# Adjacency tiles split in half-tile pieces over four buffers, with the final tile loaded and multiplied chunk by chunk

A Trainium2 kernel in raw Bass, reviewed for correctness before it was run.

## The reference

~~~python
import numpy as np
import jax
import jax.numpy as jnp
def _softmax(x, axis=-1):
    return jax.nn.softmax(x, axis=axis)
def _gelu(x):
    return jax.nn.gelu(x, approximate=True)
def _silu(x):
    return jax.nn.silu(x)
def _sigmoid(x):
    return jax.nn.sigmoid(x)
def _layernorm(x, axis=-1, eps=1e-05):
    m = jnp.mean(x, axis=axis, keepdims=True)
    v = jnp.var(x, axis=axis, keepdims=True)
    return (x - m) / jnp.sqrt(v + eps)
def _scatter_add(tgt, idx, src, axis=0):
    return tgt.at[idx].add(src)
def _segment_sum(src, seg, n):
    return jax.ops.segment_sum(src, seg, n)
kernel_name = 'mk_adj_resnorm_d1_adj_r2_853fbe'
def setup_inputs(seed: int=0):
    np.random.seed(seed)
    _w = jnp.asarray
    def _rec_inputs():
        import jax
        import jax.numpy as jnp
        _gk = jax.random.key(seed)
        x = -0.000929 + 1 * jax.random.normal(jax.random.fold_in(_gk, 1), (8192, 64), jnp.float32)
        _a = jax.random.bernoulli(jax.random.fold_in(_gk, 2), 0.00195312, (8192, 8192))
        _a = jnp.logical_or(_a, jnp.swapaxes(_a, -1, -2))
        _a = jnp.logical_or(_a, jnp.eye(8192, dtype=bool))
        _af = _a.astype(jnp.float32)
        _af = _af * jax.random.uniform(jax.random.fold_in(_gk, 3), (8192, 8192), jnp.float32, 0.05, 1)
        adj = _af
        return (x, adj)
    x, adj = _rec_inputs()
    def _L0_gnn_setup():
        import jax, jax.numpy as jnp
        import numpy as np
        P_DROP = 0.1
        key = jax.random.key(seed)
        k1, k2, k3 = jax.random.split(key, 3)
        N, D = (8192, 64)
        x = jax.random.normal(k1, (N, D), dtype=jnp.float32)
        adj = jax.random.uniform(k2, (N, N), dtype=jnp.float32)
        u = jax.random.uniform(k3, (N, D), dtype=jnp.float32)
        return {'x': x, 'adj': adj, 'u': u}
    _L0_gnn_all = _L0_gnn_setup()
    _L0_gnn_in = {k: v for k, v in _L0_gnn_all.items() if k in ('u',)}
    del _L0_gnn_all
    return {'x': x, 'adj': adj, 'L0_gnn_u': _L0_gnn_in['u']}
def reference(x, adj, L0_gnn_u):
    import jax
    import jax.numpy as jnp
    def _L0_gnn_ref(x, adj, u):
        import jax, jax.numpy as jnp
        import numpy as np
        P_DROP = 0.1
        keep = (u >= P_DROP).astype(x.dtype)
        x_drop = x * keep / (1.0 - P_DROP)
        return jnp.matmul(adj, x_drop)
    x = _layernorm(x + _L0_gnn_ref(x, adj, L0_gnn_u), axis=-1)
    return x
_drawn_inputs = setup_inputs
def setup_inputs(seed=0):
    import zlib
    import numpy as np
    out = dict(_drawn_inputs(seed))
    spreads = {}
    factors = {}
    for name, (base, spread) in spreads.items():
        noise = np.random.default_rng([zlib.crc32(name.encode()), seed]).standard_normal(out[name].shape)
        drawn = base * np.exp(spread * noise) if base else spread * noise
        out[name] = jnp.asarray(drawn.astype(out[name].dtype))
    for name, factor in factors.items():
        out[name] = (out[name] * factor).astype(out[name].dtype)
    return out
~~~

## The kernel before

This version passed the check below.

~~~python
from contextlib import ExitStack
import concourse.bass as bass
from concourse import mybir
P = 128
N = 8192
D = 64
CHUNKS = N // P
BLOCK = 1024
BLOCKS = N // BLOCK
CHUNKS_PER_BLOCK = BLOCK // P
BANK = 512
HALVES = BLOCK // BANK
K_PER_TILE = 4
TILE = K_PER_TILE * BLOCK
TILES = CHUNKS // K_PER_TILE
SLOTS = 4
SPLITS = 2
GROUPS = TILES // SLOTS
DMA = 16
P_DROP = 0.1
EPS = 1e-5
def dropout_matmul_layernorm(nc, x, u, adj, out):
    fp32 = mybir.dt.float32
    fp32r = mybir.dt.float32r
    ALU = mybir.AluOpType
    ACT = mybir.ActivationFunctionType
    AX = mybir.AxisListType
    x_dram = x.rearrange("(p c) d -> p (c d)", p=P)
    u_dram = u.rearrange("(p c) d -> p (c d)", p=P)
    out_dram = out.rearrange("(p c) d -> p (c d)", p=P)
    out_cols = CHUNKS_PER_BLOCK * D
    with ExitStack() as ctx:
        def sbuf(name, shape, dt=fp32):
            return ctx.enter_context(nc.sbuf_tensor(name, shape, dt))
        def psum(name, shape):
            return ctx.enter_context(nc.psum_tensor(name, shape, fp32))
        def semaphore(name):
            return ctx.enter_context(nc.semaphore(name))
        x_sb = sbuf("x_sb", [P, CHUNKS, D])
        dropped = sbuf("dropped", [P, CHUNKS, D])
        weights = sbuf("weights", [P, CHUNKS, 2 * D], fp32r)
        raw = sbuf("raw", [P, SLOTS, TILE])
        high = sbuf("high", [P, SPLITS, TILE], fp32r)
        low = sbuf("low", [P, SPLITS, TILE], fp32r)
        join = sbuf("join", [P, D])
        sums = sbuf("sums", [P, BLOCK])
        rows = sbuf("rows", [P, CHUNKS_PER_BLOCK, D])
        stats = sbuf("stats", [P, CHUNKS_PER_BLOCK, 6])
        mean = sbuf("mean", [P, CHUNKS_PER_BLOCK])
        apart = sbuf("apart", [P, CHUNKS_PER_BLOCK])
        squares = sbuf("squares", [P, CHUNKS_PER_BLOCK])
        between = sbuf("between", [P, CHUNKS_PER_BLOCK])
        var_eps = sbuf("var_eps", [P, CHUNKS_PER_BLOCK])
        std = sbuf("std", [P, CHUNKS_PER_BLOCK])
        rstd = sbuf("rstd", [P, CHUNKS_PER_BLOCK])
        centred = sbuf("centred", [P, CHUNKS_PER_BLOCK, D])
        normed = sbuf("normed", [P, CHUNKS_PER_BLOCK, D])
        acc = psum("acc", [P, BLOCK])
        turned = psum("turned", [P, CHUNKS_PER_BLOCK, D])
        x_loaded = semaphore("x_loaded")
        u_loaded = semaphore("u_loaded")
        raw_loaded = [semaphore(f"raw_loaded{s}") for s in range(SLOTS)]
        drop_scaled = semaphore("drop_scaled")
        x_dropped = semaphore("x_dropped")
        weights_high = semaphore("weights_high")
        weights_ready = semaphore("weights_ready")
        join_zeroed = semaphore("join_zeroed")
        join_half = semaphore("join_half")
        join_ready = semaphore("join_ready")
        high_ready = semaphore("high_ready")
        low_ready = semaphore("low_ready")
        tile_multiplied = semaphore("tile_multiplied")
        sums_ready = semaphore("sums_ready")
        block_turned = semaphore("block_turned")
        rows_ready = semaphore("rows_ready")
        stats_ready = semaphore("stats_ready")
        halves_joined = semaphore("halves_joined")
        moments_ready = semaphore("moments_ready")
        var_ready = semaphore("var_ready")
        std_ready = semaphore("std_ready")
        rstd_ready = semaphore("rstd_ready")
        centred_ready = semaphore("centred_ready")
        normed_ready = semaphore("normed_ready")
        out_stored = semaphore("out_stored")
        block = ctx.enter_context(nc.Block())
        @block.sync
        def _(sp):
            sp.dma_start(dropped[:, :, :], u_dram).then_inc(u_loaded, DMA)
            sp.dma_start(x_sb[:, :, :], x_dram).then_inc(x_loaded, DMA)
            for s in range(SLOTS):
                sp.dma_start(raw[:, s, :], adj[s]).then_inc(raw_loaded[s], DMA)
            with sp.Fori(1, BLOCKS * GROUPS) as g:
                for s in range(SLOTS):
                    sp.wait_ge(low_ready, (g - 1) * SLOTS + s + 1)
                    sp.dma_start(raw[:, s, :], adj[g * SLOTS + s]).then_inc(raw_loaded[s], DMA)
        @block.gpsimd
        def _(pool):
            nc.gpsimd.memset(join[:, :], 0.0).then_inc(join_zeroed, 1)
            pool.wait_ge(join_zeroed, 1)
            nc.gpsimd.affine_select(out=join[:, :], in_=join[:, :], compare_op=ALU.not_equal, fill=1.0,
                                    base=0, pattern=[[-1, D]], channel_multiplier=1).then_inc(join_half, 1)
            pool.wait_ge(join_half, 1)
            nc.gpsimd.affine_select(out=join[:, :], in_=join[:, :], compare_op=ALU.not_equal, fill=1.0,
                                    base=-D, pattern=[[-1, D]], channel_multiplier=1).then_inc(join_ready, 1)
            def finish(b, first):
                pool.wait_ge(moments_ready, b + 1)
                nc.gpsimd.tensor_tensor(
                    centred[:, :, :], rows[:, :, :],
                    mean[:, :].unsqueeze(2).broadcast_to([P, CHUNKS_PER_BLOCK, D]),
                    ALU.subtract).then_inc(centred_ready, 1)
                pool.wait_ge(centred_ready, b + 1)
                pool.wait_ge(rstd_ready, b + 1)
                if not first:
                    pool.wait_ge(out_stored, b * DMA)
                nc.gpsimd.tensor_tensor(
                    normed[:, :, :], centred[:, :, :],
                    rstd[:, :].unsqueeze(2).broadcast_to([P, CHUNKS_PER_BLOCK, D]),
                    ALU.mult).then_inc(normed_ready, 1)
                pool.wait_ge(normed_ready, b + 1)
                pool.dma_start(out_dram[:, bass.ds(b * out_cols, out_cols)],
                               normed[:, :, :]).then_inc(out_stored, DMA)
            finish(0, True)
            with pool.Fori(1, BLOCKS) as b:
                finish(b, False)
            pool.wait_ge(out_stored, BLOCKS * DMA)
        @block.scalar
        def _(act):
            act.wait_ge(x_dropped, 1)
            nc.scalar.copy(weights[:, :, 0:D], dropped[:, :, :]).then_inc(weights_high, 1)
            def split_high(b, g, s, after_multiply=True):
                t = b * TILES + g * SLOTS + s
                act.wait_ge(raw_loaded[s], (b * GROUPS + g + 1) * DMA)
                if after_multiply:
                    act.wait_ge(tile_multiplied, t - SPLITS + 1)
                nc.scalar.copy(high[:, s % SPLITS, :], raw[:, s, :]).then_inc(high_ready, 1)
            def take_sums(b, first=False):
                act.wait_ge(tile_multiplied, (b + 1) * TILES)
                nc.scalar.copy(sums[:, :], acc[:, :]).then_inc(sums_ready, 1)
            def deviation(b):
                act.wait_ge(var_ready, b + 1)
                nc.scalar.activation(std[:, :], var_eps[:, :], ACT.Sqrt).then_inc(std_ready, 1)
            for s in range(SLOTS):
                split_high(0, 0, s, s >= SPLITS)
            with act.Fori(0, BLOCKS - 1) as b:
                with act.Fori(1, GROUPS) as g:
                    for s in range(SLOTS):
                        split_high(b, g, s)
                split_high(b + 1, 0, 0)
                take_sums(b)
                for s in range(1, SLOTS):
                    split_high(b + 1, 0, s)
                deviation(b)
            with act.Fori(1, GROUPS) as g:
                for s in range(SLOTS):
                    split_high(BLOCKS - 1, g, s)
            take_sums(BLOCKS - 1)
            deviation(BLOCKS - 1)
        @block.vector
        def _(dve):
            dve.wait_ge(u_loaded, DMA)
            nc.vector.tensor_scalar(dropped[:, :, :], dropped[:, :, :], P_DROP, 1.0 / (1.0 - P_DROP),
                                    ALU.is_ge, ALU.mult).then_inc(drop_scaled, 1)
            dve.wait_ge(drop_scaled, 1)
            dve.wait_ge(x_loaded, DMA)
            nc.vector.tensor_tensor(dropped[:, :, :], dropped[:, :, :], x_sb[:, :, :],
                                    ALU.mult).then_inc(x_dropped, 1)
            dve.wait_ge(weights_high, 1)
            nc.vector.tensor_tensor(weights[:, :, D:2 * D], dropped[:, :, :],
                                    weights[:, :, 0:D].bitcast(fp32),
                                    ALU.subtract).then_inc(weights_ready, 1)
            def split_low(b, g, s):
                t = b * TILES + g * SLOTS + s
                dve.wait_ge(high_ready, t + 1)
                nc.vector.tensor_tensor(low[:, s % SPLITS, :], raw[:, s, :],
                                        high[:, s % SPLITS, :].bitcast(fp32),
                                        ALU.subtract).then_inc(low_ready, 1)
            def statistics(b, first):
                dve.wait_ge(block_turned, b + 1)
                if first is False:
                    dve.wait_ge(normed_ready, b)
                nc.vector.tensor_tensor(
                    rows[:, :, :], turned[:, :, :],
                    x_sb[:, bass.ds(b * CHUNKS_PER_BLOCK, CHUNKS_PER_BLOCK), :],
                    ALU.add).then_inc(rows_ready, 1)
                dve.wait_ge(rows_ready, b + 1)
                for c in range(CHUNKS_PER_BLOCK):
                    last = nc.vector.bn_stats(stats[:, c, :], rows[:, c, :])
                last.then_inc(stats_ready, 1)
                dve.wait_ge(stats_ready, b + 1)
                nc.vector.tensor_tensor(mean[:, :], stats[:, :, 1], stats[:, :, 4], ALU.add)
                nc.vector.tensor_tensor(apart[:, :], stats[:, :, 1], stats[:, :, 4],
                                        ALU.subtract)
                nc.vector.tensor_tensor(squares[:, :], stats[:, :, 2], stats[:, :, 5],
                                        ALU.add).then_inc(halves_joined, 1)
                dve.wait_ge(halves_joined, b + 1)
                nc.vector.scalar_tensor_tensor(between[:, :], apart[:, :], 0.25, apart[:, :],
                                               ALU.mult, ALU.mult)
                nc.vector.tensor_scalar(squares[:, :], squares[:, :], 1.0 / D, EPS,
                                        ALU.mult, ALU.add)
                nc.vector.tensor_scalar(mean[:, :], mean[:, :], 0.5, None,
                                        ALU.mult).then_inc(moments_ready, 1)
                dve.wait_ge(moments_ready, b + 1)
                nc.vector.tensor_tensor(var_eps[:, :], squares[:, :], between[:, :],
                                        ALU.add).then_inc(var_ready, 1)
            def reciprocal(b):
                dve.wait_ge(std_ready, b + 1)
                nc.vector.reciprocal(rstd[:, :], std[:, :]).then_inc(rstd_ready, 1)
            for s in range(SLOTS):
                split_low(0, 0, s)
            def middle_block(b, first):
                with dve.Fori(1, GROUPS) as g:
                    for s in range(SLOTS):
                        split_low(b, g, s)
                for s in range(SLOTS - 1):
                    split_low(b + 1, 0, s)
                statistics(b, first)
                split_low(b + 1, 0, SLOTS - 1)
                reciprocal(b)
            middle_block(0, True)
            with dve.Fori(1, BLOCKS - 1) as b:
                middle_block(b, False)
            with dve.Fori(1, GROUPS) as g:
                for s in range(SLOTS):
                    split_low(BLOCKS - 1, g, s)
            statistics(BLOCKS - 1, False)
            reciprocal(BLOCKS - 1)
        @block.tensor
        def _(pe):
            def multiply(b, t):
                pe.wait_ge(low_ready, b * TILES + t + 1)
                for j in range(K_PER_TILE):
                    k = t * K_PER_TILE + j
                    for part in (high, low):
                        for h in range(HALVES):
                            cols = slice(h * BANK, (h + 1) * BANK)
                            src = slice(j * BLOCK + h * BANK, j * BLOCK + (h + 1) * BANK)
                            last = nc.tensor.matmul(
                                acc[:, cols], weights[:, k, :], part[:, t % SPLITS, src],
                                start=(k == 0 and part is high),
                                stop=(k == CHUNKS - 1 and part is low))
                last.then_inc(tile_multiplied, 1)
            def turn(b):
                for c in range(CHUNKS_PER_BLOCK):
                    last = nc.tensor.matmul(turned[:, c, :], sums[:, c * P:(c + 1) * P], join[:, :],
                                            start=True, stop=True)
                last.then_inc(block_turned, 1)
            pe.wait_ge(weights_ready, 1)
            multiply(0, 0)
            def middle_block(b):
                for t in range(1, TILES):
                    multiply(b, t)
                pe.wait_ge(sums_ready, b + 1)
                multiply(b + 1, 0)
                turn(b)
            pe.wait_ge(join_ready, 1)
            with pe.Fori(0, BLOCKS - 1) as b:
                middle_block(b)
            for t in range(1, TILES):
                multiply(BLOCKS - 1, t)
            pe.wait_ge(sums_ready, BLOCKS)
            turn(BLOCKS - 1)
def kernel(x, adj, L0_gnn_u):
    import numpy as np
    import concourse.bacc as bacc
    from concourse.bass_utils import run_bass_kernel_spmd
    tiles = np.asarray(adj).reshape(P, BLOCKS, CHUNKS_PER_BLOCK, P, TILES, K_PER_TILE)
    tiles = tiles.transpose(1, 4, 3, 5, 2, 0).reshape(BLOCKS * TILES, P, TILE)
    arrays = {
        "x_dram": np.ascontiguousarray(x),
        "u_dram": np.ascontiguousarray(L0_gnn_u),
        "adj_dram": np.ascontiguousarray(tiles),
    }
    nc = bacc.Bacc("TRN2", target_bir_lowering=False, num_devices=1)
    fp32 = mybir.dt.float32
    args = [nc.dram_tensor(name, a.shape, fp32, kind="ExternalInput").ap() for name, a in arrays.items()]
    out = nc.dram_tensor("out_dram", (N, D), fp32, kind="ExternalOutput").ap()
    dropout_matmul_layernorm(nc, *args, out)
    got = run_bass_kernel_spmd(nc, [arrays], core_ids=[0])
    return got.results[0]["out_dram"]
~~~

## The change

The high/low split of each adjacency tile now works on pieces of two K chunks in place of four, over four buffers that take the same SBUF, so ACT, DVE and PE hand work on at a finer grain. The final tile is loaded by four separate DMAs, each with its own semaphore, and is split and multiplied one chunk at a time to shorten the tail after the last load. Arithmetic and accumulation order are meant to stay the same.

~~~diff
--- before.py
+++ after.py
@@ -13,9 +13,13 @@
 K_PER_TILE = 4
 TILE = K_PER_TILE * BLOCK
 TILES = CHUNKS // K_PER_TILE
 SLOTS = 4
-SPLITS = 2
+K_PER_PIECE = 2
+PIECES = K_PER_TILE // K_PER_PIECE
+PIECE = K_PER_PIECE * BLOCK
+SPLITS = 4
+LAST = BLOCKS * TILES - 1
 GROUPS = TILES // SLOTS
 DMA = 16
 P_DROP = 0.1
 EPS = 1e-5
@@ -39,10 +43,10 @@
         x_sb = sbuf("x_sb", [P, CHUNKS, D])
         dropped = sbuf("dropped", [P, CHUNKS, D])
         weights = sbuf("weights", [P, CHUNKS, 2 * D], fp32r)
         raw = sbuf("raw", [P, SLOTS, TILE])
-        high = sbuf("high", [P, SPLITS, TILE], fp32r)
-        low = sbuf("low", [P, SPLITS, TILE], fp32r)
+        high = sbuf("high", [P, SPLITS, PIECE], fp32r)
+        low = sbuf("low", [P, SPLITS, PIECE], fp32r)
         join = sbuf("join", [P, D])
         sums = sbuf("sums", [P, BLOCK])
         rows = sbuf("rows", [P, CHUNKS_PER_BLOCK, D])
         stats = sbuf("stats", [P, CHUNKS_PER_BLOCK, 6])
@@ -59,8 +63,9 @@
         turned = psum("turned", [P, CHUNKS_PER_BLOCK, D])
         x_loaded = semaphore("x_loaded")
         u_loaded = semaphore("u_loaded")
         raw_loaded = [semaphore(f"raw_loaded{s}") for s in range(SLOTS)]
+        last_loaded = [semaphore(f"last_loaded{j}") for j in range(K_PER_TILE)]
         drop_scaled = semaphore("drop_scaled")
         x_dropped = semaphore("x_dropped")
         weights_high = semaphore("weights_high")
         weights_ready = semaphore("weights_ready")
@@ -68,9 +73,9 @@
         join_half = semaphore("join_half")
         join_ready = semaphore("join_ready")
         high_ready = semaphore("high_ready")
         low_ready = semaphore("low_ready")
-        tile_multiplied = semaphore("tile_multiplied")
+        multiplied = semaphore("multiplied")
         sums_ready = semaphore("sums_ready")
         block_turned = semaphore("block_turned")
         rows_ready = semaphore("rows_ready")
         stats_ready = semaphore("stats_ready")
@@ -82,18 +87,30 @@
         centred_ready = semaphore("centred_ready")
         normed_ready = semaphore("normed_ready")
         out_stored = semaphore("out_stored")
         block = ctx.enter_context(nc.Block())
+        def last_place(j):
+            buffer = (LAST * PIECES + j // K_PER_PIECE) % SPLITS
+            start = j % K_PER_PIECE * BLOCK
+            return buffer, slice(start, start + BLOCK)
         @block.sync
         def _(sp):
             sp.dma_start(dropped[:, :, :], u_dram).then_inc(u_loaded, DMA)
             sp.dma_start(x_sb[:, :, :], x_dram).then_inc(x_loaded, DMA)
             for s in range(SLOTS):
                 sp.dma_start(raw[:, s, :], adj[s]).then_inc(raw_loaded[s], DMA)
-            with sp.Fori(1, BLOCKS * GROUPS) as g:
+            def load(g, s):
+                sp.wait_ge(low_ready, ((g - 1) * SLOTS + s + 1) * PIECES)
+                sp.dma_start(raw[:, s, :], adj[g * SLOTS + s]).then_inc(raw_loaded[s], DMA)
+            with sp.Fori(1, BLOCKS * GROUPS - 1) as g:
                 for s in range(SLOTS):
-                    sp.wait_ge(low_ready, (g - 1) * SLOTS + s + 1)
-                    sp.dma_start(raw[:, s, :], adj[g * SLOTS + s]).then_inc(raw_loaded[s], DMA)
+                    load(g, s)
+            for s in range(SLOTS - 1):
+                load(BLOCKS * GROUPS - 1, s)
+            sp.wait_ge(low_ready, (LAST - SLOTS + 1) * PIECES)
+            for j in range(K_PER_TILE):
+                chunk = slice(j * BLOCK, (j + 1) * BLOCK)
+                sp.dma_start(raw[:, SLOTS - 1, chunk], adj[LAST][:, chunk]).then_inc(last_loaded[j], DMA)
         @block.gpsimd
         def _(pool):
             nc.gpsimd.memset(join[:, :], 0.0).then_inc(join_zeroed, 1)
             pool.wait_ge(join_zeroed, 1)
@@ -126,35 +143,47 @@
         @block.scalar
         def _(act):
             act.wait_ge(x_dropped, 1)
             nc.scalar.copy(weights[:, :, 0:D], dropped[:, :, :]).then_inc(weights_high, 1)
-            def split_high(b, g, s, after_multiply=True):
-                t = b * TILES + g * SLOTS + s
+            def split_high(b, g, s, first=False):
                 act.wait_ge(raw_loaded[s], (b * GROUPS + g + 1) * DMA)
-                if after_multiply:
-                    act.wait_ge(tile_multiplied, t - SPLITS + 1)
-                nc.scalar.copy(high[:, s % SPLITS, :], raw[:, s, :]).then_inc(high_ready, 1)
-            def take_sums(b, first=False):
-                act.wait_ge(tile_multiplied, (b + 1) * TILES)
+                for i in range(PIECES):
+                    q = s * PIECES + i
+                    if not (first and q < SPLITS):
+                        act.wait_ge(multiplied, (b * TILES + g * SLOTS) * PIECES + q - SPLITS + 1)
+                    nc.scalar.copy(high[:, q % SPLITS, :],
+                                   raw[:, s, i * PIECE:(i + 1) * PIECE]).then_inc(high_ready, 1)
+            def split_last_high():
+                for j in range(K_PER_TILE):
+                    buffer, chunk = last_place(j)
+                    act.wait_ge(last_loaded[j], DMA)
+                    act.wait_ge(multiplied, LAST * PIECES + j // K_PER_PIECE - SPLITS + 1)
+                    nc.scalar.copy(high[:, buffer, chunk],
+                                   raw[:, SLOTS - 1, j * BLOCK:(j + 1) * BLOCK]).then_inc(high_ready, 1)
+            def take_sums(b, count):
+                act.wait_ge(multiplied, count)
                 nc.scalar.copy(sums[:, :], acc[:, :]).then_inc(sums_ready, 1)
             def deviation(b):
                 act.wait_ge(var_ready, b + 1)
                 nc.scalar.activation(std[:, :], var_eps[:, :], ACT.Sqrt).then_inc(std_ready, 1)
             for s in range(SLOTS):
-                split_high(0, 0, s, s >= SPLITS)
+                split_high(0, 0, s, True)
             with act.Fori(0, BLOCKS - 1) as b:
                 with act.Fori(1, GROUPS) as g:
                     for s in range(SLOTS):
                         split_high(b, g, s)
                 split_high(b + 1, 0, 0)
-                take_sums(b)
+                take_sums(b, (b + 1) * TILES * PIECES)
                 for s in range(1, SLOTS):
                     split_high(b + 1, 0, s)
                 deviation(b)
-            with act.Fori(1, GROUPS) as g:
+            with act.Fori(1, GROUPS - 1) as g:
                 for s in range(SLOTS):
                     split_high(BLOCKS - 1, g, s)
-            take_sums(BLOCKS - 1)
+            for s in range(SLOTS - 1):
+                split_high(BLOCKS - 1, GROUPS - 1, s)
+            split_last_high()
+            take_sums(BLOCKS - 1, LAST * PIECES + K_PER_TILE)
             deviation(BLOCKS - 1)
         @block.vector
         def _(dve):
             dve.wait_ge(u_loaded, DMA)
@@ -168,13 +197,22 @@
             nc.vector.tensor_tensor(weights[:, :, D:2 * D], dropped[:, :, :],
                                     weights[:, :, 0:D].bitcast(fp32),
                                     ALU.subtract).then_inc(weights_ready, 1)
             def split_low(b, g, s):
-                t = b * TILES + g * SLOTS + s
-                dve.wait_ge(high_ready, t + 1)
-                nc.vector.tensor_tensor(low[:, s % SPLITS, :], raw[:, s, :],
-                                        high[:, s % SPLITS, :].bitcast(fp32),
-                                        ALU.subtract).then_inc(low_ready, 1)
+                for i in range(PIECES):
+                    q = s * PIECES + i
+                    dve.wait_ge(high_ready, (b * TILES + g * SLOTS) * PIECES + q + 1)
+                    nc.vector.tensor_tensor(low[:, q % SPLITS, :], raw[:, s, i * PIECE:(i + 1) * PIECE],
+                                            high[:, q % SPLITS, :].bitcast(fp32),
+                                            ALU.subtract).then_inc(low_ready, 1)
+            def split_last_low():
+                for j in range(K_PER_TILE):
+                    buffer, chunk = last_place(j)
+                    dve.wait_ge(high_ready, LAST * PIECES + j + 1)
+                    nc.vector.tensor_tensor(low[:, buffer, chunk],
+                                            raw[:, SLOTS - 1, j * BLOCK:(j + 1) * BLOCK],
+                                            high[:, buffer, chunk].bitcast(fp32),
+                                            ALU.subtract).then_inc(low_ready, 1)
             def statistics(b, first):
                 dve.wait_ge(block_turned, b + 1)
                 if first is False:
                     dve.wait_ge(normed_ready, b)
@@ -218,28 +256,38 @@
                 reciprocal(b)
             middle_block(0, True)
             with dve.Fori(1, BLOCKS - 1) as b:
                 middle_block(b, False)
-            with dve.Fori(1, GROUPS) as g:
+            with dve.Fori(1, GROUPS - 1) as g:
                 for s in range(SLOTS):
                     split_low(BLOCKS - 1, g, s)
+            for s in range(SLOTS - 1):
+                split_low(BLOCKS - 1, GROUPS - 1, s)
+            split_last_low()
             statistics(BLOCKS - 1, False)
             reciprocal(BLOCKS - 1)
         @block.tensor
         def _(pe):
+            def multiply_chunk(k, buffer, start):
+                for part in (high, low):
+                    for h in range(HALVES):
+                        last = nc.tensor.matmul(
+                            acc[:, h * BANK:(h + 1) * BANK], weights[:, k, :],
+                            part[:, buffer, start + h * BANK:start + (h + 1) * BANK],
+                            start=(k == 0 and part is high), stop=(k == CHUNKS - 1 and part is low))
+                return last
             def multiply(b, t):
-                pe.wait_ge(low_ready, b * TILES + t + 1)
+                for i in range(PIECES):
+                    q = t * PIECES + i
+                    pe.wait_ge(low_ready, b * TILES * PIECES + q + 1)
+                    for j in range(K_PER_PIECE):
+                        last = multiply_chunk(q * K_PER_PIECE + j, q % SPLITS, j * BLOCK)
+                    last.then_inc(multiplied, 1)
+            def multiply_last():
                 for j in range(K_PER_TILE):
-                    k = t * K_PER_TILE + j
-                    for part in (high, low):
-                        for h in range(HALVES):
-                            cols = slice(h * BANK, (h + 1) * BANK)
-                            src = slice(j * BLOCK + h * BANK, j * BLOCK + (h + 1) * BANK)
-                            last = nc.tensor.matmul(
-                                acc[:, cols], weights[:, k, :], part[:, t % SPLITS, src],
-                                start=(k == 0 and part is high),
-                                stop=(k == CHUNKS - 1 and part is low))
-                last.then_inc(tile_multiplied, 1)
+                    buffer, chunk = last_place(j)
+                    pe.wait_ge(low_ready, LAST * PIECES + j + 1)
+                    multiply_chunk(CHUNKS - K_PER_TILE + j, buffer, chunk.start).then_inc(multiplied, 1)
             def turn(b):
                 for c in range(CHUNKS_PER_BLOCK):
                     last = nc.tensor.matmul(turned[:, c, :], sums[:, c * P:(c + 1) * P], join[:, :],
                                             start=True, stop=True)
@@ -254,10 +302,11 @@
                 turn(b)
             pe.wait_ge(join_ready, 1)
             with pe.Fori(0, BLOCKS - 1) as b:
                 middle_block(b)
-            for t in range(1, TILES):
+            for t in range(1, TILES - 1):
                 multiply(BLOCKS - 1, t)
+            multiply_last()
             pe.wait_ge(sums_ready, BLOCKS)
             turn(BLOCKS - 1)
 def kernel(x, adj, L0_gnn_u):
     import numpy as np
~~~

## The check

The check is the build for the chip, then a run in the instruction-level simulator with its race detector on. The run must end, and the outputs must be finite and agree with the reference within bounds. The ways it can end:

A. it passes
B. a data race: two accesses to the same memory (SBUF, PSUM or DRAM) that nothing orders, a PSUM bank conflict among them
C. a semaphore race: a wait that different increments can meet, or an increment or clear that is not ordered with a wait and can change what the wait sees
D. deadlock or hang: instructions wait on each other for ever, whether the build finds the cycle, the simulator stops, or the run times out
E. NaN or inf turns up in an output or on the way
F. wrong values: finite, but they differ from the reference by more than the check allows
G. a read of memory that was never written or still holds another tile's data, or an access out of bounds
H. the build refuses the kernel: no space, an operand or instruction that the hardware rules do not allow, or a check of the builder such as low-precision accumulation
I. the chip stops the program with an error

## The review, before the run

Constants: `PIECES`=2, `PIECE`=2048, `SPLITS`=4, `LAST`=127. There are 32 pieces per block. Tiles 0..126 give 254 pieces and the final tile gives 4 chunks.

**Increment totals.** `multiplied` gets 7·32 = 224 from blocks 0..6. In block 7 it gets 2 from `multiply(b + 1, 0)`, 28 from tiles 1..14 and 4 from `multiply_last`, 258 in all. The final `take_sums` waits for `LAST * PIECES + K_PER_TILE` = 258. `high_ready` and `low_ready` also end at 258, and the last-tile waits `LAST * PIECES + j + 1` are 255..258. Each of the three has a single incrementing engine working in order. No reference to `tile_multiplied` remains.

**high/low reuse.** Global piece p uses buffer p % 4. `q % SPLITS` agrees on ACT and DVE because `(b * TILES + g * SLOTS) * PIECES` is a multiple of 8, and on PE because a block holds 32 pieces. ACT waits for `multiplied` ≥ p−3, so piece p−4 has been consumed. Only q = 0..3 of the first group skip that wait. DVE's write to `low` follows through `high_ready`, and PE read both buffers before its increment.

For the final tile `last_place` gives buffers 2, 2, 3, 3 and offsets 0, 1024, 0, 1024. Pieces 250 and 251 were the previous users. The waits are 251 for j = 0, 1 and 252 for j = 2, 3, which is exact. Concurrent use of one buffer by several engines touches disjoint columns.

**raw and its DMAs.** `load` waits for `((g - 1) * SLOTS + s + 1) * PIECES`, which means every piece of the slot's old tile has been subtracted. That also orders ACT's read, since each subtraction waits on `high_ready`. The loop covers g = 1..30, and the tail loads tiles 124..126. The last slot waits for 248, the end of tile 123, which was its previous tenant. Slots 0..2 reach 32·16 = 512 and ACT's final wait is 512. Slot 3 stops at 31·16 and ACT's last wait there, at g = 2, is 31·16. Each `last_loaded[j]` carries one DMA, so no partial counts mix.

**Deadlock at block boundaries, the place of least trust.** ACT splits q = 0, 1 of the next block, waiting for at most 32(b+1)−2, and then takes the sums. Its q = 2, 3 need at most 32(b+1). Its q = 4, 5 need 32(b+1)+1 and +2, which `multiply(b + 1, 0)` supplies once `sums_ready` arrives. DVE splits up to q = 5 before `statistics` waits for `block_turned`. PE reaches `turn(b)` needing only q = 0, 1.

ACT's q = 6, 7 need +3 and +4, from tile 1 after the turn, and those low pieces already exist. `deviation` and `reciprocal` follow without a cycle. In the final block no loads, splits or multiplies depend on the final statistics.

**PSUM.** `acc` is overwritten only after `pe.wait_ge(sums_ready, b + 1)`. `turned` is rewritten by `turn(b)` only after tile 3 of that block, whose low pieces follow the previous `statistics` in DVE order. `acc` takes two banks and `turned` one, as before. `start` fires once per bank, at k = 0 on the high part. `sums` is rewritten only after a `multiplied` count that PE reaches after the earlier turn.

**Indices and numerics.** k = `q * K_PER_PIECE + j` runs 0..63, and the last tile uses 60..63. Piece i starts at column i·2048 and so matches chunks 2i and 2i+1 of the host layout. High-then-low order per k is unchanged, so the sums are unchanged. Every high and low byte is written before it is read.

**Build.** `high` and `low` stay at 32 KiB per partition each. Four more semaphores are small beside the 256 on the core, of which some are reserved. Register expressions of the form (sum)·constant were already used, as in `(b * GROUPS + g + 1) * DMA`. `adj[LAST][:, chunk]` is plain slicing with a contiguous last dimension. The larger count of register waits is the only build-side doubt, and each value is short-lived.

Chances: A 93%, B 2%, C 1%, D 1%, E 0.5%, F 1%, G 0.5%, H 1%, I 0%.

Forecast: A

## The result

The version passed the check.

## Why

The result shows that this run ended, its race detector reported nothing and its outputs were within bounds. The lines below explain it. The slips named are reasoned, not run.

**Reuse of `high` and `low`.** With four buffers, global piece p takes the place of piece p − 4. ACT waits for `(b * TILES + g * SLOTS) * PIECES + q - SPLITS + 1`, which is p − 3, so the matmuls of piece p − 4 have been counted. DVE's write to `low` inherits that order through its wait on `high_ready`. Leaving out `* PIECES` here would let ACT overwrite a buffer that PE still reads.

**The unit change on the load side.** The loads wait for `((g - 1) * SLOTS + s + 1) * PIECES`. For g = 31, s = 0 this is 242, the end of tile 120, the previous tenant of slot 0. The old count of 121 would have let the DMA write over a tile still waiting to be split.

**The final tile.** Tiles 0 to 126 give 254 pieces. The four chunks raise `high_ready`, `low_ready` and `multiplied` to 258. `last_place` sends chunks 0 and 1 to buffer 2 and chunks 2 and 3 to buffer 3. ACT waits for 251 and 252, which cover pieces 250 and 251, the earlier users. `take_sums(BLOCKS - 1, LAST * PIECES + K_PER_TILE)` waits for 258. The formula of the other blocks, `(b + 1) * TILES * PIECES`, gives 256 for the last one. ACT would then read `acc` with two chunks still to be added.

**The four loads of the final tile.** `sp.wait_ge(low_ready, (LAST - SLOTS + 1) * PIECES)` is 248, the end of tile 123, so slot 3 is free. Each DMA then has its own `last_loaded[j]`. With one shared semaphore, increments of several DMAs in flight could meet the first wait before chunk 0 had landed, as the Trainium skill states in "DMA: Bandwidth & Descriptors".

**The block boundary.** In ACT's code, `split_high(b + 1, 0, 0)` stands before `take_sums(b, ...)`. Its two pieces need at most 32(b + 1) − 2, which the old block supplies. In PE's code, `pe.wait_ge(sums_ready, b + 1)` stands before `multiply(b + 1, 0)`. If ACT split a third tile before `take_sums`, its first piece would need 32(b + 1) + 1. ACT would wait for PE's next block while PE waited for the sums that ACT had not yet copied. One tile leaves room.

After `take_sums`, pieces 4 and 5 need `multiply(b + 1, 0)`, and pieces 6 and 7 need tile 1. The `low` halves of tile 1 precede `statistics` in DVE's code, so PE can multiply tile 1 after `turn(b)` with no cycle.

**Sums and PSUM.** k still runs 0 to 63 in order, high before low, with `start` true only at k = 0 on the high part. `acc` is restarted only after `sums_ready`.

The evidence does not settle whether the tail became shorter, how close the outputs came to the bounds, or which waits had slack in time.

## On a chip

The run leaves open the time gained and the exact rounding of the fp32r copies and matmuls on silicon; on that rounding nothing is shown. One increment on the final matmul of a piece stands for all of its matmuls, and the Trainium skill's "TensorE: Matmul & The Clock Gate" supports this, since matmuls finish in program order. No chip run is shown.

## The review in hindsight

The review forecast A and was right. The deciding step was carrying the new unit through every count. It reached 258 for the three piece semaphores, matched this against `LAST * PIECES + K_PER_TILE`, and compared the waits of 251 and 252 with pieces 250 and 251, the previous users of buffers 2 and 3. It also counted slot 3's semaphore to 31·16, which shows that moving the last load to `last_loaded` left no wait on `raw_loaded[3]` unmet.

For the block boundary it wrote out the `multiplied` value, or an upper bound on it, that each of ACT's next eight pieces needs, and for pieces 4 to 7 it named the supplier in PE's order. That closed the deadlock question from the code alone. No real flaw stands out; the doubt it left about more register waits was fairly marked as small, and the build accepted them.

## What to carry to other kernels

When a change makes a hand-over finer, recompute every wait on that semaphore in the new unit, including those on the load side and those that close a block. When the last item is cut differently from the rest, count its increments separately and check each closing wait against that total. Give each DMA in flight its own semaphore, since the Trainium skill's "DMA: Bandwidth & Descriptors" says that increments of two in flight can together meet a wait too early.
